# A change to a kernel

A Trainium2 kernel in raw Bass. Each change is traced through the code before it is run; then its result is given, and at the end why.

## The inputs

From the reference program:

~~~python
kernel_name = 'mk_seq_preln_d1_jaxref_r8_cb44a8'
~~~

The reference program's inputs, by name, type and shape:

~~~text
L0_attn_x: float32 [4, 1024, 128]
L0_attn_Wq: float32 [128, 128]
L0_attn_bq: float32 [128]
L0_attn_Wk: float32 [128, 128]
L0_attn_bk: float32 [128]
L0_attn_Wv: float32 [128, 128]
L0_attn_bv: float32 [128]
L0_attn_Wo: float32 [128, 128]
L0_attn_bo: float32 [128]
L0_attn_m: float32 [16]
L0_ffn_router_w: float32 [16, 128]
L0_ffn_gate_up_proj: float32 [16, 128, 256]
L0_ffn_down_proj: float32 [16, 128, 128]
L0_ffn_shared_gate_w: float32 [512, 128]
L0_ffn_shared_up_w: float32 [512, 128]
L0_ffn_shared_down_w: float32 [128, 512]
~~~

## The kernel

This version passes the check below. Parts that the changes do not touch are left out, as marked.

~~~python
from contextlib import ExitStack
import numpy as np
import concourse.bass as bass
from concourse import mybir
ALU = mybir.AluOpType
ACT = mybir.ActivationFunctionType
AX = mybir.AxisListType
F32 = mybir.dt.float32
F32R = mybir.dt.float32r
I32 = mybir.dt.int32
P = 128
def build_block(nc, x, Wq, bq, Wk, bk, Wv, bv, Wo, bo, m, router_w, gate_up, down, shared_gate, shared_up,
                shared_down, out):
    B, S, D = x.shape
    HEADS = m.shape[0]
    HD = D // HEADS
    E, _, F2 = gate_up.shape
    F = F2 // 2
    SF = shared_gate.shape[0]
    T = B * S
    NT = T // P
    TB = S // P
    Q = 4
    NQ = NT // Q
    QB = TB // Q
    KC = SF // P
    NG = -(-(NT + E - 1) // Q)
    SLOT_TILES = NG * Q
    SLOTS = SLOT_TILES * P
    QKV = 3 * D
    QRING = 2
    RING = 3
    EPS = 1e-5
    EC = 4
    C1 = 4
    POOL_QUADS = 6
    assert D == P and F == P and QB == 2 and NG == 12 and KC == 4
    x_slots = nc.dram_tensor("x_slots", (SLOTS, D), F32, kind="Internal").ap()
    y_slots = nc.dram_tensor("y_slots", (SLOTS, D), F32, kind="Internal").ap()
    x_rows = x.rearrange("b (j p) d -> p (b j) d", p=P)
    out_rows = out.rearrange("b (j p) d -> p (b j) d", p=P)
    with ExitStack() as ctx:
        def sb(name, shape, dt=F32):
            return ctx.enter_context(nc.sbuf_tensor(name, shape, dt))
        def sem(name):
            return ctx.enter_context(nc.semaphore(name))
        xres = sb("xres", [P, NT, D])
        xn = sb("xn", [P, NT, D])
        hT = sb("hT", [P, 2, T], F32R)
        st1 = sb("st1", [P, NT, 6])
        mv1 = sb("mv1", [P, NT, 2])
        rs1 = sb("rs1", [P, NT])
        nm2 = sb("nm2", [P, NT])
        st2 = sb("st2", [P, NT, 6])
# ... lines 55 to 57 left out
        ident = sb("ident", [P, P])
        before = sb("before", [P, P])
# ... lines 60 to 73 left out
        score = sb("score", [P, NT])
# ... lines 75 to 79 left out
        base = sb("base", [P, E])
        pos_f = sb("pos_f", [P, NT])
        pos = sb("pos", [P, NT], I32)
        eid_f = sb("eid_f", [1, SLOT_TILES])
        eid = sb("eid", [1, NG + 3, 2, Q], I32)
        rank_key = sb("rank_key", [P, NT, E])
        run_mask = sb("run_mask", [P, E, NT])
        tile_no = sb("tile_no", [1, SLOT_TILES, E])
        with ExitStack() as attention:
            def sb_a(name, shape, dt=F32):
                return attention.enter_context(nc.sbuf_tensor(name, shape, dt))
            w_raw = sb_a("w_raw", [P, 2, EC, F2])
            qkv = sb_a("qkv", [P, QRING, Q, QKV])
# ... lines 93 to 108 left out
            rw_in = sb_a("rw_in", [E, D])
            sg_in = sb_a("sg_in", [P, KC, D])
            su_in = sb_a("su_in", [P, KC, D])
            sd_in = sb_a("sd_in", [P, SF])
        xgT = sb("xgT", [P, 2, 2, Q * P], F32R)
        e_actT = sb("e_actT", [P, 2, Q * P])
        xg = sb("xg", [P, 2, Q, D])
        eg_act = sb("eg_act", [P, 2, Q, F])
        e_act = sb("e_act", [P, 2, Q, F])
        yg = sb("yg", [P, 2, Q, D])
        key = sb("key", [P, NT, E])
        ktop = sb("ktop", [P, NT])
        hot = sb("hot", [P, E, NT])
        run = sb("run", [P, E, NT])
        past = sb("past", [1, SLOT_TILES, E])
        bank = [ctx.enter_context(nc.psum_tensor(f"bank{i}", [P, 512], F32)) for i in range(4)]
        pair = ctx.enter_context(nc.psum_tensor("quad_banks", [P, 4, 512], F32))
        ps_xT, ps_qy, ps_vk, ps_log = bank
        ps_yT, ps_y = bank[0], bank[1]
        ps_gT, ps_aT, ps_yg = bank[0], bank[1], bank[2]
        setup_bank = bank[3]
        ld_x = [sem(f"ld_x{c}") for c in range(NQ)]
        ld_we = [sem(f"ld_we{n}") for n in range(E // EC)]
        ld_wd, ld_m = sem("ld_wd"), sem("ld_m")
        ld_wa, ld_ws = sem("ld_wa"), sem("ld_ws")
        we_hi, we_lo = sem("we_hi"), sem("we_lo")
        k_col, k_id, k_pool = sem("k_col"), sem("k_id"), sem("k_pool")
        z_done, zero_st = sem("z_done"), sem("zero_st")
        dch = sem("dch")
        ach = sem("ach")
        m_step = sem("m_step")
        var1, std1, rstd1 = sem("var1"), sem("std1"), sem("rstd1")
        center_rdy, wc_mm, wc_rdy, bo_add = sem("center_rdy"), sem("wc_mm"), sem("wc_rdy"), sem("bo_add")
# ... lines 142 to 150 left out
        top_rdy, score_rdy, hs_rdy, cnt_rdy, cnt_mm, pos_rdy, eid_rdy = (
            sem("top_rdy"), sem("score_rdy"), sem("hs_rdy"), sem("cnt_rdy"), sem("cnt_mm"), sem("pos_rdy"),
            sem("eid_rdy"))
        hs_pool, scat = sem("hs_pool"), sem("scat")
        s_gu_mm, s_silu, s_act_rdy, s_hi, s_spl_rdy, s_dn_mm = (
            sem("s_gu_mm"), sem("s_silu"), sem("s_act_rdy"), sem("s_hi"), sem("s_spl_rdy"), sem("s_dn_mm"))
        yT_sb, yT_mm, y_free = sem("yT_sb"), sem("yT_mm"), sem("y_free")
        xg_ld = [sem("xg_ld0"), sem("xg_ld1")]
        gT_mm, gT_sb, e_gu_mm, e_silu, e_act_rdy = (
            sem("gT_mm"), sem("gT_sb"), sem("e_gu_mm"), sem("e_silu"), sem("e_act_rdy"))
        gT_hi = sem("gT_hi")
        aT_mm, aT_sb, e_dn_mm, yg_rdy = sem("aT_mm"), sem("aT_sb"), sem("e_dn_mm"), sem("yg_rdy")
        yg_st = [sem("yg_st0"), sem("yg_st1")]
        gat = [sem(f"gat{c}") for c in range(NQ)]
        fin, out_st = sem("fin"), sem("out_st")
        block = ctx.enter_context(nc.Block())
        def tiles(c):
            return range(Q * c, Q * c + Q)
        STEPS = NQ + 4
        SPLIT_STEPS = (1, 3, 5, 7)
        def live(c):
            return 0 <= c < NQ
        turns = [("x", 0)] + [(kind, c) for s in range(STEPS) for kind, c in (("h", s - 4), ("x", s + 1)) if live(c)]
        turn_no = {turn: n + 1 for n, turn in enumerate(turns)}
        def slots(dram, g):
            return dram[bass.ds(g * (Q * P), Q * P), :].rearrange("(j p) d -> p j d", p=P)
        def gate_up_banks(par):
            return pair[:, 2 * par:2 * par + 2, :].rearrange("p a (b n) -> p (a b) n", b=2)
        def over_groups(step, eng):
            step(0, 0, (0,))
            step(0, 1, (1, 0))
            step(1, 0, (2, 1, 0))
            step(1, 1, (3, 2, 1, 0))
            step(2, 0)
            step(2, 1)
            with eng.Fori(3, NG // 2) as i:
                step(i, 0)
                step(i, 1)
            step(NG // 2, 0, (4, 3, 2, 1))
            step(NG // 2, 1, (4, 3, 2))
            step(NG // 2 + 1, 0, (4, 3))
            step(NG // 2 + 1, 1, (4,))
        @block.sync
        def _(sp):
            for c in range(NQ):
                sp.dma_start(xres[:, Q * c:Q * c + Q, :], x_rows[:, Q * c:Q * c + Q, :]).then_inc(ld_x[c], 16)
            sp.dma_start(sg_in[:], shared_gate.rearrange("(k f) h -> f k h", f=P)).then_inc(ld_ws, 16)
            sp.dma_start(su_in[:], shared_up.rearrange("(k f) h -> f k h", f=P)).then_inc(ld_ws, 16)
            sp.dma_start(sd_in[:], shared_down).then_inc(ld_ws, 16)
            sp.dma_start(rw_in[:], router_w).then_inc(ld_ws, 16)
            sp.wait_ge(z_done, 1)
            rows = x_slots.rearrange("(p r) d -> p (r d)", p=P)
            zeros = w_raw[:, 1].rearrange("p e n -> p (e n)")
            for i in range(SLOT_TILES * D // zeros.shape[1]):
                sp.dma_start(rows[:, i * zeros.shape[1]:(i + 1) * zeros.shape[1]], zeros).then_inc(zero_st, 16)
            for n in range(E // EC):
                if n == 1:
                    sp.wait_ge(zero_st, 16 * 6)
                if n >= 2:
                    sp.wait_ge(we_lo, n - 1)
                e = slice(n * EC, n * EC + EC)
                sp.dma_start(w_raw[:, n % 2], gate_up[e].rearrange("e h f -> h e f")).then_inc(ld_we[n], 16)
            sp.dma_start(w_dn[:], down.rearrange("e f h -> f e h")).then_inc(ld_wd, 16)
            def load_group(g, par):
                sp.dma_start(xg[:, par], slots(x_slots, g)).then_inc(xg_ld[par], 16)
            def experts(i, par, stages=(3, 2, 1, 0)):
                g = i * 2 + par
                if 0 in stages:
                    if not (isinstance(i, int) and g < 2):
                        sp.wait_ge(gT_mm, g - 1)
                    load_group(g, par)
            sp.wait_ge(scat, 16 * NT)
            over_groups(experts, sp)
            for c in range(NQ):
                sp.wait_ge(fin, c + 1)
                sp.dma_start(out_rows[:, Q * c:Q * c + Q, :], xn[:, Q * c:Q * c + Q, :]).then_inc(out_st, 16)
            sp.wait_ge(out_st, 16 * NQ)
        @block.gpsimd
        def _(pool):
            g = nc.gpsimd
            g.memset(eps_col[:], EPS)
            g.memset(zero_col[:], 0.0).then_inc(k_col, 1)
# ... lines 233 to 237 left out
            g.memset(w_raw[:, 1], 0.0).then_inc(z_done, 1)
            pool.wait_ge(z_done, 1)
            g.affine_select(out=ident[:], in_=ident[:], compare_op=ALU.not_equal, fill=1.0, base=0,
                            pattern=[[-1, P]], channel_multiplier=1).then_inc(k_id, 1)
            g.affine_select(out=before[:], in_=before[:], compare_op=ALU.is_gt, fill=0.0, base=0,
                            pattern=[[1, P]], channel_multiplier=-1)
            g.affine_select(out=head_mask[:], in_=head_mask[:], compare_op=ALU.is_ge, fill=0.0, base=0,
                            pattern=[[-HD, HEADS], [0, HD]], channel_multiplier=1).then_inc(k_pool, 1)
            g.affine_select(out=run_mask[:], in_=run_mask[:], compare_op=ALU.not_equal, fill=0.0, base=0,
                            pattern=[[0, E], [1, NT]], channel_multiplier=0)
            g.iota(rank_key[:], pattern=[[0, NT], [-1, E]], base=E, channel_multiplier=0,
                   allow_small_or_imprecise_dtypes=True)
            g.iota(tile_no[:], pattern=[[1, SLOT_TILES], [0, E]], base=0, channel_multiplier=0,
                   allow_small_or_imprecise_dtypes=True)
            pool.wait_ge(k_pool, 1)
            g.affine_select(out=head_mask[:], in_=head_mask[:], compare_op=ALU.is_ge, fill=0.0, base=HD - 1,
                            pattern=[[HD, HEADS], [0, HD]], channel_multiplier=-1).then_inc(k_pool, 1)
            def scale_heads(c, col, r_col, done):
                pool.wait_ge(rn_rdy, c + 1)
                v = qkv[:, c % QRING, :, col:col + D].rearrange("p j (n d) -> p j n d", d=HD)
                r = rn[:, c % 2, :, r_col:r_col + HEADS].unsqueeze(3).broadcast_to([P, Q, HEADS, HD])
                g.tensor_tensor(v, v, r, ALU.mult).then_inc(done, 1)
            def add_bo(c):
                if c == 0:
                    pool.wait_ge(ld_wa, 16 * 8)
                pool.wait_ge(var1, c + 1)
                pool.wait_ge(xT_mm, turn_no["x", c])
                r = xres[:, Q * c:Q * c + Q, :]
                g.tensor_tensor(r, r, b_o[:].unsqueeze(1).broadcast_to([P, Q, D]), ALU.add).then_inc(bo_add, 1)
            def hT_lo(c):
                pool.wait_ge(hT_hi_rdy, c + 1)
                g.tensor_tensor(hT[:, 1, 512 * c:512 * c + 512], hT_raw[:, c % 2],
                                hT[:, 0, 512 * c:512 * c + 512].bitcast(F32), ALU.subtract).then_inc(hT_rdy, 1)
            def split_lo(n):
                e = slice(n * EC, n * EC + EC)
                pool.wait_ge(we_hi, n + 1)
                g.tensor_tensor(w_gu[:, 1, e, :], w_raw[:, n % 2], w_gu[:, 0, e, :].bitcast(F32), ALU.subtract
                                ).then_inc(we_lo, 1)
            for s in range(STEPS):
# ... lines 277 to 282 left out
                if s in SPLIT_STEPS:
                    split_lo(SPLIT_STEPS.index(s))
            pool.wait_ge(score_rdy, 1)
            pool.wait_ge(xT_mm, 2 * NQ)
            for c in range(POOL_QUADS):
                t = slice(Q * c, Q * c + Q)
                g.tensor_tensor(xn[:, t, :], xn[:, t, :], score[:, t].unsqueeze(2).broadcast_to([P, Q, D]), ALU.mult
                                ).then_inc(hs_pool, 1)
            pool.wait_ge(zero_st, 16 * 6)
            pool.wait_ge(pos_rdy, 1)
            for t in range(NT):
                if t < Q * POOL_QUADS:
                    pool.wait_ge(hs_pool, t // Q + 1)
                else:
                    pool.wait_ge(hs_rdy, t - Q * POOL_QUADS + 1)
                g.indirect_dma_start(out=x_slots, out_offset=bass.IndirectOffsetOnAxis(ap=pos[:, t:t + 1], axis=0),
                                     in_=xn[:, t, :], in_offset=None).then_inc(scat, 16)
            for s in yg_st:
                pool.wait_ge(s, 16 * NG // 2)
            for t in range(NT):
                g.indirect_dma_start(out=xn[:, t, :], out_offset=None, in_=y_slots,
                                     in_offset=bass.IndirectOffsetOnAxis(ap=pos[:, t:t + 1], axis=0)
                                     ).then_inc(gat[t // Q], 16)
        @block.scalar
        def _(act):
            a = nc.scalar
            act.dma_start(m_col[:], m.unsqueeze(1).broadcast_to([HEADS, HD])).then_inc(ld_m, 16)
            for dst, src in ((w_qkv[:, 0:D], Wq), (w_qkv[:, D:2 * D], Wk), (w_qkv[:, 2 * D:QKV], Wv),
                             (b_qkv[:, 0:D], bq.partition_broadcast(P)), (b_qkv[:, D:2 * D], bk.partition_broadcast(P)),
                             (b_qkv[:, 2 * D:QKV], bv.partition_broadcast(P)),
                             (b_o[:], bo.partition_broadcast(P)), (w_o[:], Wo)):
                act.dma_start(dst, src).then_inc(ld_wa, 16)
            act.wait_ge(ld_m, 16)
            act.wait_ge(k_col, 1)
            a.activation(m_tmp[:, 0:1], m_col[:], ACT.Exp, bias=zero_col[:], scale=-1.0).then_inc(ach, 1)
            act.wait_ge(m_step, 1)
            a.activation(m_tmp[:, 3:4], m_tmp[:, 2:3], ACT.Exp, bias=zero_col[:],
                         scale=-float(np.log(S))).then_inc(ach, 1)
            def std(dst, mv, var, done, c):
                t = slice(Q * c, Q * c + Q)
                act.wait_ge(var, c + 1)
                a.activation(dst[:, t], mv[:, t, 1], ACT.Sqrt, bias=eps_col[:], scale=1.0).then_inc(done, 1)
            def norm_h(c):
                act.wait_ge(rstd2, c + 1)
                for t in tiles(c):
                    last = a.activation(xn[:, t, :], xres[:, t, :], ACT.Identity, bias=nm2[:, t:t + 1],
                                        scale=rs2[:, t:t + 1])
                last.then_inc(h_rdy, 1)
            def xT_copy(c):
                act.wait_ge(xT_mm, turn_no["x", c])
                if c >= 2:
                    act.wait_ge(qkv_mm, 2 * (c - 1))
                a.copy(xT[:, c % 2], ps_xT[:]).then_inc(xT_sb, 1)
            def hT_hi(c):
                act.wait_ge(xT_mm, turn_no["h", c])
                if c >= 2:
                    act.wait_ge(hT_rdy, c - 1)
                a.copy(hT_raw[:, c % 2], ps_xT[:]).then_inc(xT_sb, 1)
                act.wait_ge(xT_sb, turn_no["h", c])
                a.copy(hT[:, 0, 512 * c:512 * c + 512], hT_raw[:, c % 2]).then_inc(hT_hi_rdy, 1)
            def square(c):
                act.wait_ge(qkv_sb, 2 * (c + 1))
                if c >= 1:
                    act.wait_ge(ss_done, c)
                a.activation(sq[:], qkv[:, c % QRING, :, 0:2 * D], ACT.Square).then_inc(sq_done, 1)
            def head_norms(c):
                act.wait_ge(ssum, c + 1)
                if c >= 2:
                    act.wait_ge(q_rdy, c - 1)
                a.activation(rn[:, c % 2], ss[:, c % 2], ACT.Sqrt).then_inc(nrm, 1)
            def qT_copy(c):
                act.wait_ge(qT_mm, c + 1)
                if c >= RING:
                    act.wait_ge(y_mm, c - RING + 1)
                a.copy(qT[:, c % RING], ps_qy[:]).then_inc(qT_sb, 1)
            def wb_copy(b):
                act.wait_ge(wb_mm, b + 1)
                if b >= 2:
                    act.wait_ge(y_mm, QB * (b - 1))
                a.copy(wb[:, b % 2], ps_vk[:, D:2 * D]).then_inc(wb_rdy, 1)
            def split_hi(n):
                act.wait_ge(ld_we[n], 16)
                a.copy(w_gu[:, 0, n * EC:n * EC + EC, :], w_raw[:, n % 2]).then_inc(we_hi, 1)
            def weights_hi(n):
                act.wait_ge(su_mm, n + 1)
                dst = (sgT, suT, sdT, rwT)[n][:, 0]
                a.copy(dst, setup_bank[:, 0:dst.shape[1]]).then_inc(su_cp, 1)
            def silu_shared(c, k):
                n = c * KC + k
                act.wait_ge(s_gu_mm, n + 1)
                a.activation(sg_act[:, k % 2], pair[:, 2 * (k % 2)], ACT.Silu).then_inc(s_silu, 1)
            def hi_shared(c, k):
                act.wait_ge(s_act_rdy, c * KC + k + 1)
                if not (isinstance(c, int) and c == 0 and k < 2):
                    act.wait_ge(s_dn_mm, c * KC + k - 1)
                a.copy(s_spl[:, k % 2, 0], s_act[:, k % 2]).then_inc(s_hi, 1)
            act.wait_ge(wc_mm, 1)
            a.copy(w_c[:], pair[:, 0, 0:QKV]).then_inc(wc_rdy, 1)
            xT_copy(0)
            std(rs1, mv1, var1, std1, 0)
# ... lines 383 to 410 left out
            hi_shared(0, 1)
            act.wait_ge(top_rdy, 1)
            a.activation(score[:], top[:], ACT.Sigmoid).then_inc(score_rdy, 1)
            act.wait_ge(score_rdy, 1)
            act.wait_ge(xT_mm, 2 * NQ)
            for t in range(Q * POOL_QUADS, NT):
                a.activation(xn[:, t, :], xn[:, t, :], ACT.Copy, scale=score[:, t:t + 1]).then_inc(hs_rdy, 1)
            silu_shared(0, 3)
            hi_shared(0, 2)
            def yT_copy(c):
                act.wait_ge(s_dn_mm, (c + 1) * KC)
                a.copy(yT[:], ps_yT[:]).then_inc(yT_sb, 1)
            def shared(lo, hi):
                if lo > 0:
                    silu_shared(lo, 0)
                    for k in range(1, KC):
                        silu_shared(lo, k)
                        hi_shared(lo, k - 1)
                with act.Fori(lo + 1, hi) as c:
                    silu_shared(c, 0)
                    hi_shared(c - 1, KC - 1)
                    silu_shared(c, 1)
                    hi_shared(c, 0)
                    yT_copy(c - 1)
                    for k in range(2, KC):
                        silu_shared(c, k)
                        hi_shared(c, k - 1)
                hi_shared(hi - 1, KC - 1)
                yT_copy(hi - 1)
            def experts(i, par, stages=(4, 3, 2, 1, 0)):
                g = i * 2 + par
                if 4 in stages:
                    act.wait_ge(yg_rdy, g - 3)
                    act.dma_start(slots(y_slots, g - 4), yg[:, par]).then_inc(yg_st[par], 16)
                if 1 in stages:
                    act.wait_ge(e_gu_mm, g)
                    a.activation(eg_act[:, (par - 1) % 2], gate_up_banks((par - 1) % 2)[:, :, 0:F],
                                 ACT.Silu).then_inc(e_silu, 1)
                if 0 in stages:
                    act.wait_ge(gT_mm, g + 1)
                    a.copy(xgT[:, par, 0], ps_gT[:]).then_inc(gT_hi, 1)
                if 3 in stages:
                    act.wait_ge(e_dn_mm, g - 2)
                    if not (isinstance(i, int) and g < 5):
                        act.wait_ge(yg_st[(par - 5) % 2], (i + (par - 5) // 2 + 1) * 16)
                    a.copy(yg[:, (par - 3) % 2].rearrange("p j d -> p (j d)"), ps_yg[:]).then_inc(yg_rdy, 1)
            shared(0, C1)
            over_groups(experts, act)
            shared(C1, NQ)
        @block.vector
        def _(dve):
            v = nc.vector
            links = [0]
            def link(ins):
                links[0] += 1
                ins.then_inc(dch, 1)
                dve.wait_ge(dch, links[0])
            def stats(c, st, mv, done):
                for t in tiles(c):
                    last = v.bn_stats(st[:, t, :], xres[:, t, :])
                link(last)
                for t in tiles(c):
                    last = v.bn_aggr(mv[:, t, :], st[:, t, :])
                last.then_inc(done, 1)
            def x_stats(c):
                dve.wait_ge(ld_x[c], 16)
                stats(c, st1, mv1, var1)
            def x_scales(c):
                t = slice(Q * c, Q * c + Q)
                dve.wait_ge(std1, c + 1)
                v.reciprocal(rs1[:, t], rs1[:, t]).then_inc(rstd1, 1)
            def h_scales(c):
                t = slice(Q * c, Q * c + Q)
                dve.wait_ge(std2, c + 1)
                link(v.reciprocal(rs2[:, t], rs2[:, t]))
                v.scalar_tensor_tensor(out=nm2[:, t], in0=mv2[:, t, 0], scalar=-1.0, in1=rs2[:, t], op0=ALU.mult,
                                       op1=ALU.mult).then_inc(rstd2, 1)
            def take_qkv(c):
                dve.wait_ge(rstd1, c + 1)
                if c >= QRING:
                    dve.wait_ge(qT_mm, c - QRING + 1)
                    dve.wait_ge(vk_mm, c - QRING + 1)
                for j, t in enumerate(tiles(c)):
                    if j % 2 == 0:
                        dve.wait_ge(qkv_mm, 2 * c + j // 2 + 1)
                    last = v.scalar_tensor_tensor(out=qkv[:, c % QRING, j, :], in0=pair[:, j, 0:QKV],
                                                  scalar=rs1[:, t:t + 1], in1=b_qkv[:], op0=ALU.mult, op1=ALU.add)
                    if j % 2:
                        last.then_inc(qkv_sb, 1)
            def head_sums(c):
                dve.wait_ge(sq_done, c + 1)
                if c >= 2:
                    dve.wait_ge(nrm, c - 1)
                v.tensor_reduce(ss[:, c % 2], sq[:].rearrange("p j (n d) -> p j n d", d=HD), AX.X, ALU.add
                                ).then_inc(ss_done, 1)
                dve.wait_ge(ss_done, c + 1)
                v.tensor_scalar(ss[:, c % 2], ss[:, c % 2], 1e-24, None, ALU.max).then_inc(ssum, 1)
            def inv_norms(c):
                dve.wait_ge(nrm, c + 1)
                v.reciprocal(rn[:, c % 2], rn[:, c % 2]).then_inc(rn_rdy, 1)
            def mask_vk(b):
                dve.wait_ge(vk_mm, QB * (b + 1))
                if b >= 2:
                    dve.wait_ge(wb_mm, b - 1)
                v.tensor_tensor(vkm[:, b % 2], ps_vk[:, 0:D], head_mask[:], ALU.mult).then_inc(vkm_rdy, 1)
            def add_attn(c):
                dve.wait_ge(y_mm, c + 1)
                dve.wait_ge(bo_add, c + 1)
                r = xres[:, Q * c:Q * c + Q, :]
                v.tensor_tensor(r, ps_qy[:].rearrange("p (j d) -> p j d", d=D), r, ALU.add).then_inc(x1_rdy, 1)
                dve.wait_ge(x1_rdy, c + 1)
                stats(c, st2, mv2, var2)
            def weights_lo(n):
                dve.wait_ge(su_cp, n + 1)
                w = (sgT, suT, sdT, rwT)[n]
                v.tensor_tensor(w[:, 1], setup_bank[:, 0:w.shape[2]], w[:, 0].bitcast(F32), ALU.subtract
                                ).then_inc(su_lo, 1)
            def act_shared(c, k):
                dve.wait_ge(s_silu, c * KC + k + 1)
                if not (isinstance(c, int) and c == 0 and k < 2):
                    dve.wait_ge(s_spl_rdy, c * KC + k - 1)
                v.tensor_tensor(s_act[:, k % 2], pair[:, 2 * (k % 2) + 1], sg_act[:, k % 2], ALU.mult
                                ).then_inc(s_act_rdy, 1)
            def lo_shared(c, k):
                dve.wait_ge(s_hi, c * KC + k + 1)
                v.tensor_tensor(s_spl[:, k % 2, 1], s_act[:, k % 2], s_spl[:, k % 2, 0].bitcast(F32), ALU.subtract
                                ).then_inc(s_spl_rdy, 1)
# ... lines 538 to 570 left out
            lo_shared(0, 0)
            dve.wait_ge(log_mm, NQ)
            dve.wait_ge(k_pool, 2)
            logits = ps_log[:].rearrange("p (t e) -> p t e", e=E)
# ... lines 575 to 579 left out
            link(v.tensor_tensor(hot[:].rearrange("p e t -> p t e"), key[:],
                                 ktop[:].unsqueeze(2).broadcast_to([P, NT, E]), ALU.is_equal))
            v.tensor_reduce(cnt[:], hot[:], AX.X, ALU.add).then_inc(cnt_rdy, 1)
            link(v.tensor_tensor_scan(run[:].rearrange("p e t -> p (e t)"), run_mask[:].rearrange("p e t -> p (e t)"),
                                      hot[:].rearrange("p e t -> p (e t)"), 0.0, ALU.mult, ALU.add))
# ... lines 585 to 596 left out
            link(v.tensor_reduce(pos_f[:], run[:].rearrange("p e t -> p t e"), AX.X, ALU.add))
            v.tensor_copy(pos[:], pos_f[:]).then_inc(pos_rdy, 1)
            act_shared(0, 3)
            lo_shared(0, 2)
# ... lines 601 to 603 left out
            v.tensor_scalar(eid[:, 3:NG + 3, 0], eid_f[:].rearrange("o (g j) -> o g j", j=Q), float(E - 1), float(D), ALU.min,
                            ALU.mult).then_inc(eid_rdy, 1)
            v.tensor_scalar(eid[:, 1:NG + 1, 1], eid_f[:].rearrange("o (g j) -> o g j", j=Q), float(E - 1), float(D), ALU.min,
                            ALU.mult).then_inc(eid_rdy, 1)
            def add_shared(c):
                dve.wait_ge(yT_mm, c + 1)
                r = xres[:, bass.ds(c * Q, Q), :]
                v.tensor_tensor(r, ps_y[:].rearrange("p (j d) -> p j d", d=D), r, ALU.add).then_inc(y_free, 1)
            def shared(lo, hi):
                if lo > 0:
                    act_shared(lo, 0)
                    for k in range(1, KC):
                        act_shared(lo, k)
                        lo_shared(lo, k - 1)
                with dve.Fori(lo + 1, hi) as c:
                    act_shared(c, 0)
                    lo_shared(c - 1, KC - 1)
                    act_shared(c, 1)
                    lo_shared(c, 0)
                    act_shared(c, 2)
                    lo_shared(c, 1)
                    add_shared(c - 1)
                    act_shared(c, 3)
                    lo_shared(c, 2)
                lo_shared(hi - 1, KC - 1)
                add_shared(hi - 1)
            def experts(i, par, stages=(3, 2, 1, 0)):
                g = i * 2 + par
                if 1 in stages:
                    dve.wait_ge(e_silu, g)
                    v.tensor_tensor(e_act[:, (par - 1) % 2], gate_up_banks((par - 1) % 2)[:, :, F:F2],
                                    eg_act[:, (par - 1) % 2], ALU.mult).then_inc(e_act_rdy, 1)
                if 0 in stages:
                    dve.wait_ge(gT_hi, g + 1)
                    v.tensor_tensor(xgT[:, par, 1], ps_gT[:], xgT[:, par, 0].bitcast(F32), ALU.subtract
                                    ).then_inc(gT_sb, 1)
                if 2 in stages:
                    dve.wait_ge(aT_mm, g - 1)
                    v.tensor_copy(e_actT[:, par], ps_aT[:]).then_inc(aT_sb, 1)
            shared(0, C1)
            over_groups(experts, dve)
            shared(C1, NQ)
            for c in range(NQ):
                dve.wait_ge(gat[c], 16 * Q)
                dve.wait_ge(y_free, NQ + 1)
                r = xn[:, Q * c:Q * c + Q, :]
                v.tensor_tensor(r, r, xres[:, Q * c:Q * c + Q, :], ALU.add).then_inc(fin, 1)
        @block.tensor
        def _(pe):
            te = nc.tensor
            pe.wait_ge(k_id, 1)
            def center_weights():
                pe.wait_ge(center_rdy, 1)
                pe.wait_ge(ld_wa, 16 * 8)
                te.matmul(pair[:, 0, 0:QKV], center[:], w_qkv[:], start=True, stop=True).then_inc(wc_mm, 1)
            def turn(src, kind, c):
                n = turn_no[kind, c]
                if kind == "x":
                    pe.wait_ge(ld_x[c], 16)
                else:
                    pe.wait_ge(h_rdy, c + 1)
                if n > 1:
                    pe.wait_ge(xT_sb, n - 1)
                for j, t in enumerate(tiles(c)):
                    last = te.transpose(ps_xT[:, P * j:P * j + P], src[:, t, :], ident[:])
                last.then_inc(xT_mm, 1)
            def project(c):
                if c == 0:
                    pe.wait_ge(wc_rdy, 1)
                pe.wait_ge(xT_sb, turn_no["x", c])
                for j in range(Q):
                    if j % 2 == 0 and c >= 1:
                        pe.wait_ge(qkv_sb, 2 * (c - 1) + j // 2 + 1)
                    last = te.matmul(pair[:, j, 0:QKV], xT[:, c % 2, P * j:P * j + P], w_c[:], start=True, stop=True)
                    if j % 2:
                        last.then_inc(qkv_mm, 1)
            def v_by_k(c):
                b, h = divmod(c, QB)
                if h == 0 and b >= 1:
                    pe.wait_ge(wb_rdy, b)
                pe.wait_ge(v_rdy, c + 1)
                for j in range(Q):
                    last = te.matmul(ps_vk[:, 0:D], qkv[:, c % QRING, j, 2 * D:QKV], qkv[:, c % QRING, j, D:2 * D],
                                     start=(h == 0 and j == 0), stop=(h == QB - 1 and j == Q - 1))
                last.then_inc(vk_mm, 1)
            def fold_wo(b):
                pe.wait_ge(vkm_rdy, b + 1)
                te.matmul(ps_vk[:, D:2 * D], vkm[:, b % 2], w_o[:], start=True, stop=True).then_inc(wb_mm, 1)
            def turn_q(c):
                pe.wait_ge(q_rdy, c + 1)
                if c >= 2:
                    pe.wait_ge(x1_rdy, c - 1)
                if c >= 1:
                    pe.wait_ge(qT_sb, c)
                for j in range(Q):
                    last = te.transpose(ps_qy[:, P * j:P * j + P], qkv[:, c % QRING, j, 0:D], ident[:])
                last.then_inc(qT_mm, 1)
            def attend(c):
                pe.wait_ge(qT_sb, min(c + 2, NQ))
                pe.wait_ge(wb_rdy, c // QB + 1)
                if c >= 1:
                    pe.wait_ge(x1_rdy, c)
                for j in range(Q):
                    last = te.matmul(ps_qy[:, P * j:P * j + P], qT[:, c % RING, P * j:P * j + P], wb[:, c // QB % 2],
                                     start=True, stop=True)
                last.then_inc(y_mm, 1)
            def split_product(out, lhs, rhs):
                te.matmul(out, lhs[:, 0], rhs[:, 0], start=True, stop=False)
                te.matmul(out, lhs[:, 0], rhs[:, 1], start=False, stop=False)
                return te.matmul(out, lhs[:, 1], rhs[:, 0], start=False, stop=True)
            def route(c):
                pe.wait_ge(hT_rdy, c + 1)
                for t in tiles(c):
                    last = split_product(ps_log[:, E * t:E * t + E], hT[:, :, P * t:P * t + P], rwT)
                last.then_inc(log_mm, 1)
            def turn_weights(n):
                if n == 0:
                    pe.wait_ge(ld_ws, 16 * 4)
                else:
                    pe.wait_ge(su_lo, n)
                if n == 3:
                    last = te.transpose(setup_bank[:, 0:E], rw_in[:], ident[0:E, 0:E])
                else:
                    for k in range(KC):
                        src = (sg_in[:, k, :], su_in[:, k, :], sd_in[:, P * k:P * k + P])[n]
                        last = te.transpose(setup_bank[:, P * k:P * k + P], src, ident[:])
                last.then_inc(su_mm, 1)
            def gate_up_shared(c, k):
                n = c * KC + k
                if not (isinstance(c, int) and n < 2):
                    pe.wait_ge(s_act_rdy, n - 1)
                h = hT[:, :, bass.ds(c * 512, 512)]
                split_product(pair[:, 2 * (k % 2)], sgT[:, :, P * k:P * k + P], h)
                split_product(pair[:, 2 * (k % 2) + 1], suT[:, :, P * k:P * k + P], h).then_inc(s_gu_mm, 1)
            def down_shared(c, k):
                pe.wait_ge(s_spl_rdy, c * KC + k + 1)
                if k == 0 and not (isinstance(c, int) and c == 0):
                    pe.wait_ge(yT_sb, c)
                w, h = sdT[:, :, D * k:D * k + D], s_spl[:, k % 2]
                te.matmul(ps_yT[:], w[:, 0], h[:, 0], start=(k == 0), stop=False)
                te.matmul(ps_yT[:], w[:, 1], h[:, 0], start=False, stop=False)
                te.matmul(ps_yT[:], w[:, 0], h[:, 1], start=False, stop=(k == KC - 1)).then_inc(s_dn_mm, 1)
            turn(xres, "x", 0)
            center_weights()
            for s in range(STEPS):
                if live(s):
                    project(s)
                if live(s - 4):
                    turn(xn, "h", s - 4)
                if live(s - 3):
                    attend(s - 3)
                if s == STEPS - 2:
                    pe.wait_ge(qkv_sb, 2 * NQ)
                    gate_up_shared(0, 0)
                if s == STEPS - 1:
# ... lines 759 to 776 left out
            te.matmul(ps_vk[:, 0:E], before[:], cnt[:], start=True, stop=True)
            te.matmul(ps_vk[:, 32:32 + E], ones[:], cnt[:], start=True, stop=True).then_inc(cnt_mm, 1)
            gate_up_shared(0, 3)
            down_shared(0, 1)
            def turn_y(c, first=False):
                pe.wait_ge(yT_sb, c + 1)
                pe.wait_ge(y_free, c + 1)
                for j in range(Q):
                    last = te.transpose(ps_y[:, P * j:P * j + P], yT[:, P * j:P * j + P], ident[:])
                last.then_inc(yT_mm, 1)
            def shared(lo, hi):
                if lo > 0:
                    gate_up_shared(lo, 0)
                    gate_up_shared(lo, 1)
                    for k in range(2, KC):
                        gate_up_shared(lo, k)
                        down_shared(lo, k - 2)
                with pe.Fori(lo + 1, hi) as c:
                    gate_up_shared(c, 0)
                    down_shared(c - 1, KC - 2)
                    gate_up_shared(c, 1)
                    down_shared(c - 1, KC - 1)
                    gate_up_shared(c, 2)
                    turn_y(c - 1)
                    down_shared(c, 0)
                    gate_up_shared(c, 3)
                    down_shared(c, 1)
                down_shared(hi - 1, KC - 2)
                down_shared(hi - 1, KC - 1)
                turn_y(hi - 1)
            def columns(g, which):
                _, vals = nc.values_load_multi_w_load_instructions(
                    eid_flat[0:1, bass.ds((g * 2 + which) * Q, Q)], engines=(mybir.EngineType.PE,), min_val=0,
                    max_val=(E - 1) * D,
                    skip_runtime_bounds_check_because="VectorE made them as D * min(a count of experts, E - 1)")
                return vals
# ... lines 813 to 815 left out
            def experts(i, par, stages=(3, 2, 1, 0)):
                g = i * 2 + par
                if 1 in stages:
                    cols = columns(g, 1)
                    pe.wait_ge(gT_sb, g)
                    for j in range(Q):
                        mm = split_product(gate_up_banks((par - 1) % 2)[:, j, :],
                                           xgT[:, (par - 1) % 2, :, P * j:P * j + P],
                                           gu_cols[:, :, bass.ds(cols[j] * 2, F2)])
                    mm.then_inc(e_gu_mm, 1)
                if 0 in stages:
                    pe.wait_ge(xg_ld[par], (i + 1) * 16)
                    if not (isinstance(g, int) and g == 0):
                        pe.wait_ge(gT_sb, g)
                    for j in range(Q):
                        mm = te.transpose(ps_gT[:, P * j:P * j + P], xg[:, par, j, :], ident[:])
                    mm.then_inc(gT_mm, 1)
                if 3 in stages:
                    cols = columns(g, 0)
                    pe.wait_ge(aT_sb, g - 2)
                    if not (isinstance(g, int) and g == 3):
                        pe.wait_ge(yg_rdy, g - 3)
                    for j in range(Q):
                        mm = te.matmul(ps_yg[:, P * j:P * j + P], e_actT[:, (par - 3) % 2, P * j:P * j + P],
                                       dn_cols[:, bass.ds(cols[j], D)], start=True, stop=True)
                    mm.then_inc(e_dn_mm, 1)
                if 2 in stages:
                    pe.wait_ge(e_act_rdy, g - 1)
                    if not (isinstance(g, int) and g == 2):
                        pe.wait_ge(aT_sb, g - 2)
                    for j in range(Q):
                        mm = te.transpose(ps_aT[:, P * j:P * j + P], e_act[:, par, j, :], ident[:])
                    mm.then_inc(aT_mm, 1)
            shared(0, C1)
            pe.wait_ge(eid_rdy, 2)
# ... lines 851 to 854 left out
_INS = ["L0_attn_x", "L0_attn_Wq", "L0_attn_bq", "L0_attn_Wk", "L0_attn_bk", "L0_attn_Wv", "L0_attn_bv", "L0_attn_Wo",
        "L0_attn_bo", "L0_attn_m", "L0_ffn_router_w", "L0_ffn_gate_up_proj", "L0_ffn_down_proj",
        "L0_ffn_shared_gate_w", "L0_ffn_shared_up_w", "L0_ffn_shared_down_w"]
def kernel(**inputs):
    import concourse.bacc as bacc
    from concourse.bass_utils import run_bass_kernel_spmd
    nc = bacc.Bacc("TRN2", target_bir_lowering=False, num_devices=1)
    arrays = {name: np.ascontiguousarray(inputs[name]) for name in _INS}
    args = [nc.dram_tensor(name, a.shape, F32, kind="ExternalInput").ap() for name, a in arrays.items()]
    out = nc.dram_tensor("out", arrays["L0_attn_x"].shape, F32, kind="ExternalOutput").ap()
    build_block(nc, *args, out)
    return run_bass_kernel_spmd(nc, [arrays], core_ids=[0]).results[0]["out"]
~~~

## The check

Each version is built for the chip and then run in the instruction-level simulator with its race detector on. The run must end, and the outputs must be finite and agree with the reference within bounds. A version can fail by a data race, a semaphore race, a deadlock, NaN or inf, wrong values, a read of memory that it has not written, or a refusal by the build. The simulator fills memory that was never written with NaN and refuses most reads of bytes that still belong to an earlier tile. The race detector takes semaphore waits and drains, with what follows from them, as order. Queue order serves between TensorE's matmuls and transposes, except in the row-tile case below; on another engine it does not order a compute instruction's write after an earlier compute instruction's read, whatever the distance. It also counts as data races, when nothing orders them, two engines on one PSUM bank and 32-partition quadrant, reads included; two matmuls from different row tiles of one tiling mode into one bank and quadrant; and two Pool instructions in which different Q7 cores both read or both write the same 16 partitions, the cores being counted from each operand's start partition. A wait on an engine's compute instruction covers its earlier compute instructions. Most reads of SBUF or PSUM bytes last written under another tensor's name are refused, padding included.

## Change 1, to the kernel above

~~~diff
--- before.py
+++ after.py
@@ -28,15 +28,19 @@
     SLOT_TILES = NG * Q
     SLOTS = SLOT_TILES * P
     QKV = 3 * D
+    W = D + 1
     QRING = 2
     RING = 3
     EPS = 1e-5
     EC = 4
     C1 = 4
+    ZERO_LOADS = 8
+    ZW = SLOT_TILES * W // ZERO_LOADS
+    FINAL = (NQ - 2) // (NQ - C1 - 1)
     POOL_QUADS = 6
     assert D == P and F == P and QB == 2 and NG == 12 and KC == 4
-    x_slots = nc.dram_tensor("x_slots", (SLOTS, D), F32, kind="Internal").ap()
-    y_slots = nc.dram_tensor("y_slots", (SLOTS, D), F32, kind="Internal").ap()
+    x_slots = nc.dram_tensor("x_slots", (SLOTS, W), F32, kind="Internal").ap()
+    y_rows = nc.dram_tensor("y_rows", (1 + T, D), F32, kind="Internal").ap()
     x_rows = x.rearrange("b (j p) d -> p (b j) d", p=P)
     out_rows = out.rearrange("b (j p) d -> p (b j) d", p=P)
     with ExitStack() as ctx:
@@ -45,7 +49,7 @@
         def sem(name):
             return ctx.enter_context(nc.semaphore(name))
         xres = sb("xres", [P, NT, D])
-        xn = sb("xn", [P, NT, D])
+        h_rows = sb("h_rows", [P, NT, W])
         hT = sb("hT", [P, 2, T], F32R)
         st1 = sb("st1", [P, NT, 6])
         mv1 = sb("mv1", [P, NT, 2])
@@ -112,10 +116,11 @@
             sd_in = sb_a("sd_in", [P, SF])
         xgT = sb("xgT", [P, 2, 2, Q * P], F32R)
         e_actT = sb("e_actT", [P, 2, Q * P])
-        xg = sb("xg", [P, 2, Q, D])
+        xg = sb("xg", [P, 2, Q, W])
         eg_act = sb("eg_act", [P, 2, Q, F])
         e_act = sb("e_act", [P, 2, Q, F])
-        yg = sb("yg", [P, 2, Q, D])
+        yg = sb("yg", [P, SLOT_TILES, D])
+        home = sb("home", [P, SLOT_TILES], I32)
         key = sb("key", [P, NT, E])
         ktop = sb("ktop", [P, NT])
         hot = sb("hot", [P, E, NT])
@@ -132,6 +137,7 @@
         ld_wd, ld_m = sem("ld_wd"), sem("ld_m")
         ld_wa, ld_ws = sem("ld_wa"), sem("ld_ws")
         we_hi, we_lo = sem("we_hi"), sem("we_lo")
+        k_ids = sem("k_ids")
         k_col, k_id, k_pool = sem("k_col"), sem("k_id"), sem("k_pool")
         z_done, zero_st = sem("z_done"), sem("zero_st")
         dch = sem("dch")
@@ -160,8 +166,8 @@
             sem("gT_mm"), sem("gT_sb"), sem("e_gu_mm"), sem("e_silu"), sem("e_act_rdy"))
         gT_hi = sem("gT_hi")
         aT_mm, aT_sb, e_dn_mm, yg_rdy = sem("aT_mm"), sem("aT_sb"), sem("e_dn_mm"), sem("yg_rdy")
-        yg_st = [sem("yg_st0"), sem("yg_st1")]
-        gat = [sem(f"gat{c}") for c in range(NQ)]
+        home_rdy, back = sem("home_rdy"), sem("back")
+        ld_y = sem("ld_y")
         fin, out_st = sem("fin"), sem("out_st")
         block = ctx.enter_context(nc.Block())
         def tiles(c):
@@ -186,10 +192,9 @@
             with eng.Fori(3, NG // 2) as i:
                 step(i, 0)
                 step(i, 1)
-            step(NG // 2, 0, (4, 3, 2, 1))
-            step(NG // 2, 1, (4, 3, 2))
-            step(NG // 2 + 1, 0, (4, 3))
-            step(NG // 2 + 1, 1, (4,))
+            step(NG // 2, 0, (3, 2, 1))
+            step(NG // 2, 1, (3, 2))
+            step(NG // 2 + 1, 0, (3,))
         @block.sync
         def _(sp):
             for c in range(NQ):
@@ -201,11 +206,11 @@
             sp.wait_ge(z_done, 1)
             rows = x_slots.rearrange("(p r) d -> p (r d)", p=P)
             zeros = w_raw[:, 1].rearrange("p e n -> p (e n)")
-            for i in range(SLOT_TILES * D // zeros.shape[1]):
-                sp.dma_start(rows[:, i * zeros.shape[1]:(i + 1) * zeros.shape[1]], zeros).then_inc(zero_st, 16)
+            for i in range(ZERO_LOADS):
+                sp.dma_start(rows[:, i * ZW:(i + 1) * ZW], zeros[:, 0:ZW]).then_inc(zero_st, 16)
             for n in range(E // EC):
                 if n == 1:
-                    sp.wait_ge(zero_st, 16 * 6)
+                    sp.wait_ge(zero_st, 16 * ZERO_LOADS)
                 if n >= 2:
                     sp.wait_ge(we_lo, n - 1)
                 e = slice(n * EC, n * EC + EC)
@@ -218,12 +223,17 @@
                 if 0 in stages:
                     if not (isinstance(i, int) and g < 2):
                         sp.wait_ge(gT_mm, g - 1)
+                        sp.wait_ge(home_rdy, g - 1)
                     load_group(g, par)
             sp.wait_ge(scat, 16 * NT)
             over_groups(experts, sp)
+            sp.wait_ge(back, 16 * SLOT_TILES)
+            y_home = y_rows[1:1 + T, :].rearrange("(j p) d -> p j d", p=P)
+            for c in range(NQ):
+                sp.dma_start(h_rows[:, Q * c:Q * c + Q, 0:D], y_home[:, Q * c:Q * c + Q, :]).then_inc(ld_y, 16)
             for c in range(NQ):
                 sp.wait_ge(fin, c + 1)
-                sp.dma_start(out_rows[:, Q * c:Q * c + Q, :], xn[:, Q * c:Q * c + Q, :]).then_inc(out_st, 16)
+                sp.dma_start(out_rows[:, Q * c:Q * c + Q, :], xres[:, Q * c:Q * c + Q, :]).then_inc(out_st, 16)
             sp.wait_ge(out_st, 16 * NQ)
         @block.gpsimd
         def _(pool):
@@ -245,6 +255,8 @@
                             pattern=[[-HD, HEADS], [0, HD]], channel_multiplier=1).then_inc(k_pool, 1)
             g.affine_select(out=run_mask[:], in_=run_mask[:], compare_op=ALU.not_equal, fill=0.0, base=0,
                             pattern=[[0, E], [1, NT]], channel_multiplier=0)
+            g.iota(h_rows[:, :, D], pattern=[[P, NT]], base=1, channel_multiplier=1,
+                   allow_small_or_imprecise_dtypes=True).then_inc(k_ids, 1)
             g.iota(rank_key[:], pattern=[[0, NT], [-1, E]], base=E, channel_multiplier=0,
                    allow_small_or_imprecise_dtypes=True)
             g.iota(tile_no[:], pattern=[[1, SLOT_TILES], [0, E]], base=0, channel_multiplier=0,
@@ -286,23 +298,24 @@
             pool.wait_ge(xT_mm, 2 * NQ)
             for c in range(POOL_QUADS):
                 t = slice(Q * c, Q * c + Q)
-                g.tensor_tensor(xn[:, t, :], xn[:, t, :], score[:, t].unsqueeze(2).broadcast_to([P, Q, D]), ALU.mult
+                g.tensor_tensor(h_rows[:, t, 0:D], h_rows[:, t, 0:D], score[:, t].unsqueeze(2).broadcast_to([P, Q, D]), ALU.mult
                                 ).then_inc(hs_pool, 1)
-            pool.wait_ge(zero_st, 16 * 6)
+            pool.wait_ge(zero_st, 16 * ZERO_LOADS)
             pool.wait_ge(pos_rdy, 1)
+            pool.wait_ge(k_ids, 1)
             for t in range(NT):
                 if t < Q * POOL_QUADS:
                     pool.wait_ge(hs_pool, t // Q + 1)
                 else:
                     pool.wait_ge(hs_rdy, t - Q * POOL_QUADS + 1)
                 g.indirect_dma_start(out=x_slots, out_offset=bass.IndirectOffsetOnAxis(ap=pos[:, t:t + 1], axis=0),
-                                     in_=xn[:, t, :], in_offset=None).then_inc(scat, 16)
-            for s in yg_st:
-                pool.wait_ge(s, 16 * NG // 2)
-            for t in range(NT):
-                g.indirect_dma_start(out=xn[:, t, :], out_offset=None, in_=y_slots,
-                                     in_offset=bass.IndirectOffsetOnAxis(ap=pos[:, t:t + 1], axis=0)
-                                     ).then_inc(gat[t // Q], 16)
+                                     in_=h_rows[:, t, :], in_offset=None).then_inc(scat, 16)
+            for g_no in range(NG):
+                pool.wait_ge(home_rdy, g_no + 1)
+                pool.wait_ge(yg_rdy, g_no + 1)
+                for n in range(Q * g_no, Q * g_no + Q):
+                    g.indirect_dma_start(out=y_rows, out_offset=bass.IndirectOffsetOnAxis(ap=home[:, n:n + 1], axis=0),
+                                         in_=yg[:, n, :], in_offset=None).then_inc(back, 16)
         @block.scalar
         def _(act):
             a = nc.scalar
@@ -325,7 +338,7 @@
             def norm_h(c):
                 act.wait_ge(rstd2, c + 1)
                 for t in tiles(c):
-                    last = a.activation(xn[:, t, :], xres[:, t, :], ACT.Identity, bias=nm2[:, t:t + 1],
+                    last = a.activation(h_rows[:, t, 0:D], xres[:, t, :], ACT.Identity, bias=nm2[:, t:t + 1],
                                         scale=rs2[:, t:t + 1])
                 last.then_inc(h_rdy, 1)
             def xT_copy(c):
@@ -414,7 +427,7 @@
             act.wait_ge(score_rdy, 1)
             act.wait_ge(xT_mm, 2 * NQ)
             for t in range(Q * POOL_QUADS, NT):
-                a.activation(xn[:, t, :], xn[:, t, :], ACT.Copy, scale=score[:, t:t + 1]).then_inc(hs_rdy, 1)
+                a.activation(h_rows[:, t, 0:D], h_rows[:, t, 0:D], ACT.Copy, scale=score[:, t:t + 1]).then_inc(hs_rdy, 1)
             silu_shared(0, 3)
             hi_shared(0, 2)
             def yT_copy(c):
@@ -437,11 +450,8 @@
                         hi_shared(c, k - 1)
                 hi_shared(hi - 1, KC - 1)
                 yT_copy(hi - 1)
-            def experts(i, par, stages=(4, 3, 2, 1, 0)):
+            def experts(i, par, stages=(3, 2, 1, 0)):
                 g = i * 2 + par
-                if 4 in stages:
-                    act.wait_ge(yg_rdy, g - 3)
-                    act.dma_start(slots(y_slots, g - 4), yg[:, par]).then_inc(yg_st[par], 16)
                 if 1 in stages:
                     act.wait_ge(e_gu_mm, g)
                     a.activation(eg_act[:, (par - 1) % 2], gate_up_banks((par - 1) % 2)[:, :, 0:F],
@@ -451,9 +461,8 @@
                     a.copy(xgT[:, par, 0], ps_gT[:]).then_inc(gT_hi, 1)
                 if 3 in stages:
                     act.wait_ge(e_dn_mm, g - 2)
-                    if not (isinstance(i, int) and g < 5):
-                        act.wait_ge(yg_st[(par - 5) % 2], (i + (par - 5) // 2 + 1) * 16)
-                    a.copy(yg[:, (par - 3) % 2].rearrange("p j d -> p (j d)"), ps_yg[:]).then_inc(yg_rdy, 1)
+                    a.copy(yg[:, bass.ds((g - 3) * Q, Q), :], ps_yg[:].rearrange("p (j d) -> p j d", d=D)
+                           ).then_inc(yg_rdy, 1)
             shared(0, C1)
             over_groups(experts, act)
             shared(C1, NQ)
@@ -609,7 +618,10 @@
                 dve.wait_ge(yT_mm, c + 1)
                 r = xres[:, bass.ds(c * Q, Q), :]
                 v.tensor_tensor(r, ps_y[:].rearrange("p (j d) -> p j d", d=D), r, ALU.add).then_inc(y_free, 1)
-            def shared(lo, hi):
+            def add_experts(c):
+                r = xres[:, bass.ds(c * Q, Q), :]
+                v.tensor_tensor(r, r, h_rows[:, bass.ds(c * Q, Q), 0:D], ALU.add).then_inc(fin, 1)
+            def shared(lo, hi, first=False):
                 if lo > 0:
                     act_shared(lo, 0)
                     for k in range(1, KC):
@@ -625,6 +637,11 @@
                     add_shared(c - 1)
                     act_shared(c, 3)
                     lo_shared(c, 2)
+                    if first:
+                        dve.wait_ge(ld_y, 16 * NQ)
+                        dve.wait_ge(y_free, c + 1)
+                        for n in range(FINAL):
+                            add_experts((c - (lo + 1)) * FINAL + n)
                 lo_shared(hi - 1, KC - 1)
                 add_shared(hi - 1)
             def experts(i, par, stages=(3, 2, 1, 0)):
@@ -634,6 +651,8 @@
                     v.tensor_tensor(e_act[:, (par - 1) % 2], gate_up_banks((par - 1) % 2)[:, :, F:F2],
                                     eg_act[:, (par - 1) % 2], ALU.mult).then_inc(e_act_rdy, 1)
                 if 0 in stages:
+                    dve.wait_ge(xg_ld[par], (i + 1) * 16)
+                    v.tensor_copy(home[:, bass.ds(g * Q, Q)], xg[:, par, :, D]).then_inc(home_rdy, 1)
                     dve.wait_ge(gT_hi, g + 1)
                     v.tensor_tensor(xgT[:, par, 1], ps_gT[:], xgT[:, par, 0].bitcast(F32), ALU.subtract
                                     ).then_inc(gT_sb, 1)
@@ -642,12 +661,10 @@
                     v.tensor_copy(e_actT[:, par], ps_aT[:]).then_inc(aT_sb, 1)
             shared(0, C1)
             over_groups(experts, dve)
-            shared(C1, NQ)
-            for c in range(NQ):
-                dve.wait_ge(gat[c], 16 * Q)
-                dve.wait_ge(y_free, NQ + 1)
-                r = xn[:, Q * c:Q * c + Q, :]
-                v.tensor_tensor(r, r, xres[:, Q * c:Q * c + Q, :], ALU.add).then_inc(fin, 1)
+            shared(C1, NQ, first=True)
+            dve.wait_ge(y_free, NQ + 1)
+            for c in range(FINAL * (NQ - C1 - 1), NQ):
+                add_experts(c)
         @block.tensor
         def _(pe):
             te = nc.tensor
@@ -665,7 +682,7 @@
                 if n > 1:
                     pe.wait_ge(xT_sb, n - 1)
                 for j, t in enumerate(tiles(c)):
-                    last = te.transpose(ps_xT[:, P * j:P * j + P], src[:, t, :], ident[:])
+                    last = te.transpose(ps_xT[:, P * j:P * j + P], src[:, t, 0:D], ident[:])
                 last.then_inc(xT_mm, 1)
             def project(c):
                 if c == 0:
@@ -749,7 +766,7 @@
                 if live(s):
                     project(s)
                 if live(s - 4):
-                    turn(xn, "h", s - 4)
+                    turn(h_rows, "h", s - 4)
                 if live(s - 3):
                     attend(s - 3)
                 if s == STEPS - 2:
@@ -828,7 +845,7 @@
                     if not (isinstance(g, int) and g == 0):
                         pe.wait_ge(gT_sb, g)
                     for j in range(Q):
-                        mm = te.transpose(ps_gT[:, P * j:P * j + P], xg[:, par, j, :], ident[:])
+                        mm = te.transpose(ps_gT[:, P * j:P * j + P], xg[:, par, j, 0:D], ident[:])
                     mm.then_inc(gT_mm, 1)
                 if 3 in stages:
                     cols = columns(g, 0)
~~~

### Trace

1. The hunks in order.
- Constants: W=129, ZERO_LOADS, ZW and FINAL added. x_slots rows widen to 129; y_slots becomes y_rows (1+T rows).
- xn becomes h_rows [P,NT,W]; xg gets W columns; yg grows to 48 tiles; home (I32) is new.
- Semaphores: k_ids, home_rdy, back and ld_y added; yg_st and gat removed.
- over_groups: stage 4 and the last step removed.
- sync: eight zero stores, a home_rdy wait, then a `back` wait, y loads, and output from xres.
- gpsimd: an iota of ids; scatters of 129 columns; 48 scatters through home into y_rows.
- scalar: norm_h and the score scaling address h_rows; the stage 4 store is removed; the yg copy goes to a dynamic slot.
- vector: add_experts, its calls inside the last `shared`, the home copy, a new tail.
- tensor: transposes sliced to 0:D.

2. Sizes. NG == 12, with `16 * 6` zero stores of EC*F2 = 1024 columns, gives SLOT_TILES*D = 6144. NT=32 and E=16 fit (47/4 rounds to 12), so NQ=8 and T=4096. Then ZW = 48*129//8 = 774, and 8*774 = 6192 = 48*129, so x_slots is covered exactly. 774 is below the 1024 columns of zeros. Both waits on zero_st now ask for 128, the full total, before w_raw[:,1] is reloaded and before the scatters.

3. Ids. The iota gives 1 + 128t + p in column D. The scatter of `h_rows[:, t, :]` reads it after `pool.wait_ge(k_ids, 1)`. Other writers of h_rows (norm_h, score scaling) stop at column D-1, so the id column survives. The largest id, 4096, is exact in fp32 and is the last row of a 4097-row y_rows. The 0:D columns are ordered by hs_pool and hs_rdy as before.

4. Group loads. Can xg[par] be overwritten before the new DVE read? Group g overwrites g-2. The load waits `gT_mm, g - 1` and `home_rdy, g - 1`; the home copy of g-2 is increment g-1. For g=2 that is 1, for g=7 it is 6, for g=11 it is 10. Groups 0 and 1 have no earlier occupant. DVE waits `xg_ld[par], (i + 1) * 16`: 16 for g=0, 64 for g=6 (i=3), 96 for g=11 (i=5). No later load of that parity can add to the count before home_rdy, so two loads never share a wait.

5. Pipeline ends. Step (6,0) handles group 9 in stage 3, 10 in stage 2 and 11 in stage 1; (6,1) handles 10 and 11; (7,0) handles 11 in stage 3. ACT makes twelve yg_rdy increments. The first ACT copy is at g=3, slots 0:4; a middle one at g=8 writes 20:24; the last at g=14 writes 44:48. Each yg slot is written once, so ACT's removed yg_st wait guarded a reuse that no longer exists. ps_yg reuse is still held by PE's `yg_rdy, g - 3`.

6. Return scatter. Pool waits home_rdy and yg_rdy at g_no+1 before tiles 4g_no to 4g_no+3. Slot n*128+p is x_slots row (n,p), matching yg[p,n] and home[p,n]. Real tokens each have one slot, so rows 1 to 4096 are each written once. `y_home` starts at row 1 with the same (j p) split, and is read after `back` reaches 768, the total of 48 DMAs.

7. Padding slots. Their rows are zero, so home is 0, and 2048 slots target y_rows row 0. Is this harmful? Within one DMA, duplicates are individually written and one lands, by the DMA page of the Trainium skill, titled "DMA: Bandwidth & Descriptors"; row 0 is never read, so values are safe. Between DMAs, however, nothing orders two writes of row 0: Pool issues up to 48 scatters without a wait on `back`. If the detector resolves scatter rows by index, this is a write-write race. The passing kernel has 32 unordered scatters into x_slots, so whole-tensor marking alone would already have been reported; that leaves resolved rows or looser treatment of indirect destinations. The code does not decide between them, so this stays open.

8. Reload into h_rows. Earlier readers are the PE transposes (Pool and ACT wait xT_mm 16), the in-place score scaling and the scatters. SP waited `scat, 16 * NT` before the groups, so the loads overwrite finished data. DVE waits `ld_y, 16 * NQ` = 128, the whole total.

9. Final adds. FINAL = 6//3 = 2. The loop runs c=5,6,7 and treats blocks 0,1, then 2,3, then 4,5; the tail does 6,7. PE's `y_free, c + 1` before turn_y implies one initial increment, so add_shared(c) brings y_free to c+2. At c=5 the wait is 6, covering block 4; at c=7 it is 8, covering block 6. The tail waits 9, covering block 7. fin rises in block order, and SP's output reads a block no later add touches.

10. Deadlock. DVE stops on ld_y in its first trip of `shared(C1, NQ)`. ld_y needs back, which needs yg_rdy 12 and home_rdy 12; both come from over_groups, already issued by every engine before that `shared`. SP waits on fin only after queueing the loads. No cycle appears.

11. Space, per partition. Expert region: 8192+4096+4128+4096+4096+24576+192+2048+128+2048+2048+3072 = 58720. Main region: xres 16384, h_rows 16512, hT 32768, rank_key, run_mask and tile_no 7168, statistics 2432, constants 2048, about 1200 small. Declarations left out, inferred from uses: w_gu 32768, w_dn 8192, shared weights 12416, sg_act, s_act and s_spl 16384, yT 2048. That is about 150300, so about 209000 against about 208 KiB. It fits with some 4 KB spare, but hidden shapes make it an estimate.

12. Overlay. The larger yg pushes key, hot, run and past further over attention buffers, likely sg_in, su_in and sd_in. The key lines are left out, but they follow DVE's wait `log_mm, NQ`; routing needs hT_rdy and rwT, after all weight transposes and the attention chain. home is written after xg_ld, later still. Each is written before it is read under its name.

13. Operands. `xg[:, par, :, D]` is [P,4] fp32 into I32 in SBUF on DVE, legal. ACT reads PSUM and writes SBUF fp32. Iota writes SBUF only. Transpose inputs are still 128 wide.

14. Weighing. The arithmetic, counts and buffer lifetimes agree at every place traced. Two risks remain: unordered writes of the dump row 0, and the tight space sum. The riskiest access is the scatter through home; for live rows it is closed by `sp.wait_ge(back, 16 * SLOT_TILES)`, and row 0 is never read. The forecast is a pass, with a data race on row 0 as the main alternative.

Verdict before the run: it passes the check (chance of passing: 69 in 100).

### Result

The version failed with a data race.

~~~text
RaceCondition: Single-core race (core 0)
WRITE(y_rows) without proper synchronization with prior op WRITE(y_rows) that updates back to 32, but this WRITE only waited on back >= 0. Both are SDMA packets (numbered per (queue, engine) ring, over the whole run, in the order their producers registered them): prior is packets on SWDGE queue 0 (qPoolDynamic) engines 7,8,9,10,11,12,13,14,15 (#33 on engine 0); current is packets on SWDGE queue 0 (qPoolDynamic) engines 14,15 (#35 on engine 0): the two DMAs spray these bytes over their engines differently (or the simulator does not know which engine moves which byte of one of them, as for a DMA [cut]
Prior Instruction I-402 :  PL DMACopy out=[dt.float32@y_rows_set:[[128, 4097], [1, 128]]] in=[dt.float32@yg_set+128:[[6144, 128], [1, 128]], dt.int32@home_set+1:[[48, 128], [1, 1]], R[Pool_last_index_400]] queue=qPoolDynamic mode=Copy oob_is_err=True cce_op=AluOpType.bypass single_packet=False ant_dge_precooked=False  update:S[back]+=16
Current Instruction I-408 :  PL DMACopy out=[dt.float32@y_rows_set:[[128, 4097], [1, 128]]] in=[dt.float32@yg_set+384:[[6144, 128], [1, 128]], dt.int32@home_set+3:[[48, 128], [1, 1]], R[Pool_last_index_406]] queue=qPoolDynamic mode=Copy oob_is_err=True cce_op=AluOpType.bypass single_packet=False ant_dge_precooked=False  update:S[back]+=16
~~~

## Trying a fix

Step 7 found this. I-402 and I-408 are the return scatters from `yg` tiles 1 and 3, both unordered on `back`; every zero id in `home` names row 0 of y_rows. The repair has to give each padding slot its own spare row.

~~~diff
--- before.py
+++ after.py
@@ -41,5 +41,5 @@
     assert D == P and F == P and QB == 2 and NG == 12 and KC == 4
     x_slots = nc.dram_tensor("x_slots", (SLOTS, W), F32, kind="Internal").ap()
-    y_rows = nc.dram_tensor("y_rows", (1 + T, D), F32, kind="Internal").ap()
+    y_rows = nc.dram_tensor("y_rows", (SLOTS + T, D), F32, kind="Internal").ap()
     x_rows = x.rearrange("b (j p) d -> p (b j) d", p=P)
     out_rows = out.rearrange("b (j p) d -> p (b j) d", p=P)
@@ -51,4 +51,5 @@
         xres = sb("xres", [P, NT, D])
         h_rows = sb("h_rows", [P, NT, W])
+        spare = sb("spare", [P, SLOT_TILES])
         hT = sb("hT", [P, 2, T], F32R)
         st1 = sb("st1", [P, NT, 6])
@@ -229,5 +230,5 @@
             over_groups(experts, sp)
             sp.wait_ge(back, 16 * SLOT_TILES)
-            y_home = y_rows[1:1 + T, :].rearrange("(j p) d -> p j d", p=P)
+            y_home = y_rows[SLOTS:SLOTS + T, :].rearrange("(j p) d -> p j d", p=P)
             for c in range(NQ):
                 sp.dma_start(h_rows[:, Q * c:Q * c + Q, 0:D], y_home[:, Q * c:Q * c + Q, :]).then_inc(ld_y, 16)
@@ -256,5 +257,7 @@
             g.affine_select(out=run_mask[:], in_=run_mask[:], compare_op=ALU.not_equal, fill=0.0, base=0,
                             pattern=[[0, E], [1, NT]], channel_multiplier=0)
-            g.iota(h_rows[:, :, D], pattern=[[P, NT]], base=1, channel_multiplier=1,
+            g.iota(spare[:], pattern=[[P, SLOT_TILES]], base=0, channel_multiplier=1,
+                   allow_small_or_imprecise_dtypes=True)
+            g.iota(h_rows[:, :, D], pattern=[[P, NT]], base=SLOTS, channel_multiplier=1,
                    allow_small_or_imprecise_dtypes=True).then_inc(k_ids, 1)
             g.iota(rank_key[:], pattern=[[0, NT], [-1, E]], base=E, channel_multiplier=0,
@@ -653,5 +656,6 @@
                 if 0 in stages:
                     dve.wait_ge(xg_ld[par], (i + 1) * 16)
-                    v.tensor_copy(home[:, bass.ds(g * Q, Q)], xg[:, par, :, D]).then_inc(home_rdy, 1)
+                    v.tensor_tensor(home[:, bass.ds(g * Q, Q)], xg[:, par, :, D], spare[:, bass.ds(g * Q, Q)], ALU.max
+                                    ).then_inc(home_rdy, 1)
                     dve.wait_ge(gT_hi, g + 1)
                     v.tensor_tensor(xgT[:, par, 1], ps_gT[:], xgT[:, par, 0].bitcast(F32), ALU.subtract
@@ -661,4 +665,5 @@
                     v.tensor_copy(e_actT[:, par], ps_aT[:]).then_inc(aT_sb, 1)
             shared(0, C1)
+            dve.wait_ge(k_ids, 1)
             over_groups(experts, dve)
             shared(C1, NQ, first=True)
~~~

Padding slots now take rows 0 to 6143, one each, and tokens take rows 6144 to 10239, so no two scatters share a row and none names a row twice. All values are exact in fp32, and the maximum picks the token id wherever one exists. `k_ids` also covers the earlier iota of `spare`. New risks are 192 bytes per partition in a tight SBUF and a later fault in the final adds or reloads, which the first race may have hidden. Chance of passing: 82 in 100.

The patched version passed the check.

The run confirms that distinct rows remove the race and that no further fault shows under this check; the patched version was not run on a chip. The patch cures the fault and keeps the scatters unordered. It costs 6143 more rows in `y_rows` and 192 bytes per partition. The try says that a repair "has to give each padding slot its own spare row"; completion waits on `back` between the scatters would also order them. The added `dve.wait_ge(k_ids, 1)` was not tested alone.

## Why change 1 failed

Two DMAs that write the same bytes need order between them, from a wait or a drain that shows the first one complete, whether or not the bytes are read. The rule is the check's, and the Trainium skill's page "DMA: Bandwidth & Descriptors" agrees that nothing orders DMAs across the 16 engines. Before the change each group's store went to its own rows of `y_slots`, and the indirect DMAs that followed only read them.

By the code a chip's result would not suffer: `y_home` starts at row 1, so row 0 is never read.

The trace in hindsight. Step 7 found the fault and then declined to decide it. It stated that "nothing orders two writes of row 0", yet ended with "The code does not decide between them, so this stays open", and step 14 turned that into a pass.

The argument for doubt was weak. The passing kernel's unordered scatters into `x_slots` use `pos`, one distinct slot per token. Their passing fits a checker that resolves indirect rows, and such a checker reports two unordered scatters that both hold index 0. "Looser treatment" of indirect destinations was assumed without support. The stated check takes semaphore waits and drains as order, and it makes no exception for writes to bytes that are never read.

That row 0 is never read answers only whether values are wrong, not whether a race exists. The printed facts made the race the likelier forecast: 2048 padding slots, `home` 0 for each, and no wait on `back` in the Pool loop. The patched version leaves that loop as it was and gives its scatters distinct rows to name.

To carry over. When a change scatters padding rows to one shared dump row through several indirect DMAs, check that a completion wait, or a drain that shows the earlier one complete, separates them or that no two of the DMAs name the same row; a row that nobody reads still makes a write-write race under this check.
